# A change to a kernel

A Trainium2 kernel in raw Bass. Each change is traced through the code before it is run; then its result is given, and at the end why.

## The inputs

From the reference program:

~~~python
kernel_name = 'mk_seq_preln_d4_jaxref_r8_4e0b3b'
~~~

The reference program's inputs, by name, type and shape:

~~~text
L0_attn_x: float32 [16, 512, 128]
L0_attn_qkv_w: float32 [128, 384]
L0_attn_qkv_b: float32 [384]
L0_attn_out_w: float32 [128, 128]
L0_attn_out_b: float32 [128]
L0_attn_norm1_w: float32 [128]
L0_attn_norm2_w: float32 [128]
L0_attn_mlp_w1: float32 [128, 512]
L0_attn_mlp_b1: float32 [512]
L0_attn_mlp_w2: float32 [512, 128]
L0_attn_mlp_b2: float32 [128]
L0_ffn_W_r: float32 [128, 128]
L0_ffn_W_k: float32 [128, 128]
L0_ffn_W_v: float32 [128, 128]
L0_ffn_mu_r: float32 [128]
L0_ffn_mu_k: float32 [128]
L1_attn_Wq: float32 [128, 16, 64]
L1_attn_Wkv_down: float32 [128, 32]
L1_attn_Wk_up: float32 [32, 16, 64]
L1_attn_Wv_up: float32 [32, 16, 64]
L1_attn_Wout: float32 [16, 64, 128]
L1_ffn_router_w0: float32 [128, 32]
L1_ffn_wg0: float32 [32, 128, 64]
L1_ffn_wu0: float32 [32, 128, 64]
L1_ffn_wd0: float32 [32, 64, 128]
L1_ffn_router_w1: float32 [128, 32]
L1_ffn_wg1: float32 [32, 128, 64]
L1_ffn_wu1: float32 [32, 128, 64]
L1_ffn_wd1: float32 [32, 64, 128]
L2_attn_Wq: float32 [128, 128]
L2_attn_bq: float32 [128]
L2_attn_Wk: float32 [128, 128]
L2_attn_bk: float32 [128]
L2_attn_Wv: float32 [128, 128]
L2_attn_bv: float32 [128]
L2_attn_Wo: float32 [128, 128]
L2_attn_bo: float32 [128]
L2_ffn_router_w: float32 [8, 128]
L2_ffn_expert_weights: float32 [8, 128, 128]
L3_attn_norm_w: float32 [128]
L3_attn_in_proj_w: float32 [772, 128]
L3_attn_conv_w: float32 [512, 4]
L3_attn_conv_b: float32 [512]
L3_attn_dt_bias: float32 [4]
L3_attn_A_log: float32 [4]
L3_attn_D_param: float32 [4]
L3_attn_gate_w: float32 [256]
L3_attn_out_proj_w: float32 [128, 256]
L3_ffn_gamma1: float32 [128]
L3_ffn_Wq: float32 [128, 128]
L3_ffn_bq: float32 [128]
L3_ffn_Wdown: float32 [128, 64]
L3_ffn_bdown: float32 [64]
L3_ffn_Wup: float32 [64, 256]
L3_ffn_bup: float32 [256]
L3_ffn_Wo: float32 [128, 128]
L3_ffn_bo: float32 [128]
L3_ffn_gamma2: float32 [128]
L3_ffn_Wg: float32 [128, 8]
L3_ffn_bg: float32 [8]
L3_ffn_We: float32 [8, 128, 128]
~~~

## The kernel

This version passes the check below. Parts that the changes do not touch are left out, as marked.

~~~python
from contextlib import ExitStack
import numpy as np
import concourse.bass as bass
from concourse import mybir
ALU = mybir.AluOpType
ACT = mybir.ActivationFunctionType
AX = mybir.AxisListType.X
F32 = mybir.dt.float32
BF16 = mybir.dt.bfloat16
U32 = mybir.dt.uint32
I32 = mybir.dt.int32
SEQS, T, D = 16, 512, 128
TAPS = 4
PAD = TAPS - 1
P = 128
NT = T // P
PAIR = (0, 1)
H = 16
DH = D // H
# ... lines 20 to 26 left out
LAYERS = 8
GROUPS, CHOICES = 2, 2
SLOTS_OF_SEQ = CHOICES * NT * GROUPS
BLOCK = 2 * P
BLOCKS = SEQS * T * CHOICES // BLOCK + NE1
REGION = BLOCK + SEQS * T
# ... lines 33 to 37 left out
L1_ATTENTION, L1_EXPERTS, L2_ATTENTION = 2, 3, 4
def program(nc, dram, x_in, out, sorted_x, sorted_y, kept_x, routes, returns, starts):
    with ExitStack() as ctx:
        def sb(name, shape, dt=F32):
            return ctx.enter_context(nc.sbuf_tensor(name, shape, dt))
        def pair_sb(name, shape, dt=F32):
            return [sb(f"{name}{q}", shape, dt) for q in PAIR]
        resident = [name for name in dram if name not in SETUP_ONLY + EXPERTS_ONLY]
        W = {name: sb("w_" + name, list(dram[name].shape), dram[name].dtype)[:] for name in resident}
# ... lines 47 to 50 left out
        minus_half = sb("minus_half", [P, NT])
        X = pair_sb("x", [P, NT, D])
        A = pair_sb("a", [P, NT, D])
        B = pair_sb("b", [P, NT, D])
# ... lines 55 to 57 left out
        MV = pair_sb("mv", [P, NT, 2])
        BS = pair_sb("bs", [P, NT, 6])
        SSQ = pair_sb("ssq", [P, NT])
        RS = pair_sb("rs", [P, NT])
        VE = pair_sb("ve", [P, NT])
# ... lines 63 to 65 left out
        routed = sb("routed", [P, len(PAIR), 3 * SLOTS_OF_SEQ])
# ... lines 67 to 73 left out
        def cut(q, at, *shape):
            n = int(np.prod(shape))
            assert at + n <= 7168
            v = arena[q][:, at:at + n]
            names = " ".join("abc"[:len(shape)])
            kw = {k: s for k, s in zip("abc", shape)}
            return v.rearrange(f"p ({names}) -> p {names}", **kw) if len(shape) > 1 else v
        twin = [ctx.enter_context(nc.psum_tensor(f"twin{i}", [P, 2, 512], F32)) for i in range(4)]
        bank = [twin[i // 2][:, i % 2] for i in range(8)]
        def pb(q, b):
            return bank[4 * q + b]
# ... lines 85 to 87 left out
        for name in SETUP_ONLY:
            n = int(np.prod(dram[name].shape[1:]))
            W[name] = cut(0, at, *dram[name].shape[1:])
            at += n
        pool_of_signals = []
        class Signals(dict):
            def __missing__(self, name):
                if len(self) == len(pool_of_signals):
                    pool_of_signals.append(ctx.enter_context(nc.semaphore(f"signal{len(self)}")))
# ... lines 97 to 113 stand in the diff
                pool.memset(W["mo_wgu"][:, 0:len(PAIR) * NT * HG * HEAD_ROW], 0.0)
                for rows in spare:
# ... lines 116 to 119 left out
            def _(pe):
                pe.wait_ge(setup["weights_loaded"], 16 * len(loaded_first))
# ... lines 122 to 128 left out
                                     W["l1_wv_t"][o:o + HD1, c], W["l1_wout"][o:o + HD1, c],
                                     start=True, stop=True)
# ... lines 131 to 136 stand in the diff
                    dve.tensor_copy(aq[:, par], bank[par][:, 0:8 * LAT].rearrange("p (h c) -> p h c", c=LAT))
                for j in range(HG):
# ... lines 139 to 141 left out
                dve.wait_ge(setup["exp_a"], 1)
                dve.tensor_scalar(neg_a[:], neg_a[:], -1.0, None, ALU.mult)
            @block.scalar
            def _(act):
                act.wait_ge(setup["weights_loaded"], 16 * len(loaded_first))
                act.activation(neg_a[:], W["l3_alog"], ACT.Exp).then_inc(setup["exp_a"], 1)
                act.wait_ge(setup["zeros"], 1)
                for rows in sorted_x:
                    fronts = rows[0:NE1 * REGION].rearrange("(e r) d -> e r d", r=REGION)[:, 0:BLOCK]
                    act.dma_start(fronts.rearrange("e (p i) d -> p e (i d)", i=2),
                                  zeros[:].unsqueeze(1).broadcast_to([P, NE1, 2 * D])
                                  ).then_inc(setup["fronts_clear"], 16)
# ... lines 154 to 160 left out
        l0_k = [before(2 * of_seq + T * q, T) for q in PAIR]
        l0_cum = [before(2 * of_seq + 2 * T + 2 * T * q, 2 * T).rearrange("p (s t) -> p s t", s=2) for q in PAIR]
# ... lines 163 to 165 left out
        l0_qcs = [cut(q, 5120, 2, T) for q in PAIR]
        l0_st = [cut(q, 6144, NT - 1, 2 * P).rearrange("p c (s d) -> p c s d", s=2) for q in PAIR]
        l0_spare = [got[q][:].rearrange("p n d -> p (n d)") for q in PAIR]
        l0_q = [l0_spare[q][:, 1536:2048] for q in PAIR]
# ... lines 170 to 231 left out
        ex_in = [t[q][:].rearrange("p t d -> p (t d)") for t in (A, B, HR) for q in PAIR]
# ... lines 233 to 244 left out
        ex_start_i = flat[:, 2820:2824].bitcast(I32)
        ex_delta = flat[:, 2832:2896].rearrange("p (g e) -> p g e", g=GROUPS)
# ... lines 247 to 253 stand in the diff
            assert numbers == list(range(numbers[0], numbers[-1] + 1)), numbers
            nc.vector.sem_clear(range(numbers[0], numbers[-1] + 1))
# ... lines 256 to 259 left out
        def send_rows(pool, sg, numbers):
            for m in numbers:
                q, n = divmod(m, SLOTS_OF_SEQ)
                r = n % (NT * GROUPS)
                pool.indirect_dma_start(sorted_x[r % GROUPS],
                                        bass.IndirectOffsetOnAxis(ap=slot_of[:, q, n:n + 1], axis=0),
                                        normed[q][:, r // GROUPS], None).then_inc(sg["m_sent"], 16)
        def fetch_rows(pool, sg, numbers):
            for m in numbers:
                q, n = divmod(m, SLOTS_OF_SEQ)
                pool.indirect_dma_start(got[q][:, n], None, sorted_y,
                                        bass.IndirectOffsetOnAxis(ap=back[:, q, n:n + 1].bitcast(U32), axis=0)
                                        ).then_inc(sg["m_got"], 16)
        for first, last in PARTS:
            if first == L1_EXPERTS + 1:
                sg = Signals()
                with nc.Block(no_gpsimd_drain=True) as block:
                    @block.sync
                    def _(sp):
# ... lines 279 to 282 left out
                        sp.dma_start(kept_x[SEQS // 2], kept_x[0]).then_inc(sg["e_first_x"], 16)
# ... lines 284 to 291 left out
                        sp.wait_ge(setup["fronts_clear"], 16 * GROUPS)
# ... lines 293 to 399 left out
                    def _(dve):
                        chain = [0]
                        def done(ins):
                            chain[0] += 1
                            ins.then_inc(sg["dve_order"], 1)
                            dve.wait_ge(sg["dve_order"], chain[0])
# ... lines 406 to 472 left out
            with nc.Fori(0, SEQS // 2 if first < LAYERS else 1) as pair:
                sg = Signals()
# ... lines 475 to 494 stand in the diff
                                "b p c -> p (b c)")).then_inc(sg["m_back"], 16)
                        for q in PAIR if first <= L2_ATTENTION < last else ():
# ... lines 497 to 509 left out
                        for q in PAIR if last >= LAYERS else ():
                            dst = out[bass.ds(pair, 1), q].rearrange("b (t p) d -> p (b t) d", p=P)
                            sp.wait_ge(sg["layers_done"], q + 1)
                            sp.dma_start(dst, ht_x[q]).then_inc(sg["x_stored"], 16)
                        if last >= LAYERS:
                            sp.wait_ge(sg["x_stored"], 32)
                    @block.gpsimd
                    def _(pool):
# ... lines 518 to 531 left out
                        def l1_masks():
# ... lines 533 to 535 left out
                            def split(c):
# ... lines 537 to 542 left out
                                pool.tensor_tensor(rest[0], value, parts[:, :, :, 0],
                                                   ALU.subtract).then_inc(sg["l1_part"], 1)
# ... lines 545 to 547 left out
                                pool.tensor_tensor(rest[1], rest[0], parts[:, :, :, 1],
                                                   ALU.subtract).then_inc(sg["l1_part"], 1)
# ... lines 550 to 557 left out
                        def product(m):
# ... lines 559 to 562 left out
                            if phase == 0:
# ... lines 564 to 566 left out
                                shape = [P, H, H, DH]
                            else:
# ... lines 569 to 572 left out
                                shape = [P, H, DH, H]
                            pool.tensor_tensor(pr, left.broadcast_to(shape), right.broadcast_to(shape),
                                               ALU.mult).then_inc(sg["f_pool"], 1)
                        def finish_norms():
                            for q in PAIR:
# ... lines 578 to 581 left out
                                pool.tensor_tensor(rs, ve, minus_half[:], ALU.pow).then_inc(sg["f_rs"], 1)
# ... lines 583 to 586 left out
                        def l2_masks():
                            for c in range(QUARTETS):
# ... lines 589 to 594 left out
                        if first == L2_ATTENTION:
                            l2_clear()
                        if first == LAYERS:
                            for m in range(4 * NT):
                                product(m)
# ... lines 600 to 605 stand in the diff
                                        pool.wait_ge(sg["l3_xc"], m + 1)
                                        fetch_rows(pool, sg, (4 + m,))
# ... lines 608 to 610 left out
                                for q in PAIR:
                                    pool.wait_ge(sg["stats_ready"], n + 1)
                                    if kind[0] == "ln":
                                        pool.tensor_scalar(VE[q][:], MV[q][:, :, 1], 1.0, kind[1], ALU.mult,
                                                           ALU.add).then_inc(sg["var_eps"], 1)
                                    else:
                                        pool.tensor_scalar(VE[q][:], SSQ[q][:], 1.0 / kind[2], kind[1], ALU.mult,
                                                           ALU.add).then_inc(sg["var_eps"], 1)
                                    pool.wait_ge(sg["var_eps"], n + 1)
# ... lines 620 to 642 stand in the diff
                                    fetch_rows(pool, sg, (28 + 2 * of_layer, 29 + 2 * of_layer))
                            if layer == L1_ATTENTION:
                                l1_masks()
                            if layer == L2_ATTENTION:
# ... lines 647 to 650 left out
                            if layer == L2_ATTENTION + 1:
# ... lines 652 to 654 left out
                        if first <= L1_ATTENTION < last:
                            pool.wait_ge(sg["m_sent"], 16 * 2 * SLOTS_OF_SEQ)
                            forget(pool, sg["m_sent"])
                        if first <= L2_ATTENTION < last:
# ... lines 659 to 661 left out
                    def _(dve):
# ... lines 663 to 665 left out
                        def done(ins):
                            chain[0] += 1
                            ins.then_inc(sg["dve_order"], 1)
                            dve.wait_ge(sg["dve_order"], chain[0])
                        def rstd():
                            norm[0] += 1
                            dve.wait_ge(sg["rstd_ready"], norm[0])
                        def layernorm_stats(q):
                            for t in range(NT):
                                i = dve.bn_stats(BS[q][:, t], X[q][:, t])
                            done(i)
                            for t in range(NT):
                                i = dve.bn_aggr(MV[q][:, t], BS[q][:, t])
                            i.then_inc(sg["stats_ready"], 1)
                        def layernorm_apply(q, ready, into=A):
                            rstd()
                            for t in range(NT):
                                i = dve.tensor_scalar(into[q][:, t], X[q][:, t], MV[q][:, t, 0:1], RS[q][:, t:t + 1],
                                                      ALU.subtract, ALU.mult)
                            if ready:
                                i.then_inc(sg[ready], 1)
                            else:
                                done(i)
                        def rms_stats(q, src, sq):
                            done(dve.tensor_tensor(sq, src, src, ALU.mult))
                            dve.tensor_reduce(SSQ[q][:], sq, AX, ALU.add).then_inc(sg["stats_ready"], 1)
                        def rms_apply(q, src, dst, ready):
                            rstd()
                            for t in range(NT):
                                i = dve.tensor_scalar(dst[:, t], src[:, t], RS[q][:, t:t + 1], None, ALU.mult)
                            i.then_inc(sg[ready], 1)
                        def twin_attention(tag, beside):
# ... lines 698 to 714 left out
                            def divide(c):
                                if not 0 <= c < QUARTETS:
# ... lines 717 to 724 left out
                            def shift(c):
                                if not 0 <= c < QUARTETS:
# ... lines 727 to 731 left out
                            for c in range(-2, QUARTETS + 1):
                                for u in range(STEPS_OF):
                                    maxima(c + 2, u)
                                    beside(c, u)
                                    if tag == "l2" and u == 1:
                                        shift(c + 1)
# ... lines 738 to 751 stand in the diff
                                    if half == 0:
                                        dve.wait_ge(sg["l0_turn"], q + 1)
                                    kv = bank[KV_BANK[q][half]].rearrange("p (t d) -> p t d", t=2)
                                    bias = W["l0_bkv"].unsqueeze(1)
                                    dve.tensor_tensor(B[q][:, 2 * half:2 * half + 2], kv[:, :, 0:D],
                                                      bias[:, :, 0:D].broadcast_to([P, 2, D]), ALU.add)
                                    for u in range(2):
                                        i = dve.tensor_tensor(l0_vn[q][:, 2 * half + u],
# ... lines 760 to 763 left out
                            def weigh_lags(n):
# ... lines 765 to 767 left out
                                dve.tensor_tensor(l0_pt[n % len(l0_pt)].rearrange("p e (c t) -> p (e c) t", c=NT),
                                                  twin[n % 2][:].rearrange("p e (c t) -> p (e c) t", c=NT),
                                                  W["l0_mask"].unsqueeze(1).broadcast_to([P, 2 * NT, P]),
                                                  ALU.mult).then_inc(sg["l0_probt"], 1)
# ... lines 772 to 776 left out
                            def sum_keys(q):
                                dve.wait_ge(sg["l0_kc"], q + 1)
                                for s in range(2):
                                    dve.tensor_tensor_scan(l0_cum[q][:, s], l0_cum[q][:, s], W["l0_none"], 0.0, ALU.add,
                                                           ALU.add).then_inc(sg["l0_summed"], 1)
# ... lines 782 to 814 left out
                        def l0_channel_mix():
                            for q in PAIR:
                                layernorm_apply(q, "c_a")
                            for q in PAIR:
                                dve.wait_ge(sg["c_f"], q + 1)
                                for s in range(2):
                                    done(dve.tensor_scalar(l0_qcs[q][:, s], F[q][:, PAD - 1:PAD - 1 + T], one_minus_mu[:, s:s + 1], None,
                                                           ALU.mult))
                                    dve.scalar_tensor_tensor(l0_qcs[q][:, s], F[q][:, PAD:], W["l0f_mu"][:, s:s + 1],
                                                             l0_qcs[q][:, s], ALU.mult, ALU.add).then_inc(sg["c_x"], 1)
# ... lines 825 to 834 left out
                        def l1_attention():
# ... lines 836 to 852 left out
                            for q in PAIR:
                                dve.wait_ge(sg["l1_out_mm"], q + 1)
                                dve.tensor_tensor(X[q][:], X[q][:], pb3(q, 2), ALU.add).then_inc(sg["m_x"], 1)
# ... lines 856 to 865 left out
                        def top2_weights(q, lg, n_e, g):
# ... lines 867 to 869 left out
                            dve.tensor_tensor(w[:, 3, 0:g], m8[:, 0:g, 1], m8[:, 0:g, 0],
                                              ALU.subtract).then_inc(sg["top_shift"], 1)
# ... lines 872 to 891 left out
                        def l1_route():
# ... lines 893 to 898 left out
                            def choose(q):
# ... lines 900 to 902 left out
                                route = routed[:, q].rearrange("p (v k r) -> p v k r", v=3, k=CHOICES)
# ... lines 904 to 913 left out
                            def place(q):
                                route = routed[:, q].rearrange("p (v k r) -> p v k r", v=3, k=CHOICES)
# ... lines 916 to 922 left out
                                dve.tensor_reduce(route[:, 1, 0], mo_c[q], AX, ALU.add)
# ... lines 924 to 933 stand in the diff
                                for g in range(GROUPS):
                                    for t in range(NT):
                                        n = NT * GROUPS * k + GROUPS * t + g
                                        i = dve.scalar_tensor_tensor(
                                            X[q][:, t], got[q][:, n], back[:, q, SLOTS_OF_SEQ + n:SLOTS_OF_SEQ + n + 1],
                                            X[q][:, t], ALU.mult, ALU.add)
# ... lines 940 to 944 left out
                        def l2_attention():
                            for q in PAIR:
                                add_experts(q)
                                layernorm_stats(q)
                            for q in PAIR:
                                layernorm_apply(q, "l2_a")
# ... lines 951 to 978 left out
                            for q in PAIR:
# ... lines 980 to 982 left out
                                dve.tensor_tensor(X[q][:], X[q][:], pb3(q, 1), ALU.add).then_inc(sg["l2_added"], 1)
# ... lines 984 to 993 left out
                        def finish(with_experts=False):
# ... lines 995 to 1027 left out
                            def residual(q):
# ... lines 1029 to 1031 left out
                                dve.tensor_reduce(ht_norm[q][:, 0], B[q][:], AX, ALU.add).then_inc(sg["f_ssq"], 1)
# ... lines 1033 to 1039 left out
                            def gate(q):
# ... lines 1041 to 1045 left out
                                dve.tensor_tensor(lg, lg, red.unsqueeze(2).broadcast_to([P, NT, NE2]),
                                                  ALU.subtract).then_inc(sg["f_gate"], 1)
# ... lines 1048 to 1099 left out
                        def l3_mamba():
# ... lines 1101 to 1130 left out
                            for q in PAIR:
# ... lines 1132 to 1137 left out
                                dve.tensor_tensor(sm[:, 6], sm[:, 5], sm[:, 4], ALU.subtract).then_inc(sg["l3_dif"], 1)
# ... lines 1139 to 1188 left out
                            for q in PAIR:
                                done(dve.tensor_tensor(ma_y[q], ma_y[q], ma_z[q], ALU.mult))
                                done(dve.tensor_tensor(ma_xd[q], ma_y[q], ma_y[q], ALU.mult))
                                dve.tensor_reduce(SSQ[q][:], ma_xd[q], AX, ALU.add).then_inc(sg["stats_ready"], 1)
# ... lines 1193 to 1224 left out
                        def head_maxima(q):
# ... lines 1226 to 1229 left out
                            dve.tensor_tensor(sc, sc, red.unsqueeze(2).broadcast_to([P, NT * H, H]),
                                              ALU.subtract).then_inc(sg["f_sc"], 1)
# ... lines 1232 to 1258 left out
                    def _(act):
                        top = [0]
                        def to_f(q, wait, n, ready, scale=1.0, b=0):
                            act.wait_ge(sg[wait], n)
# ... lines 1263 to 1314 left out
                        def l0_attention():
# ... lines 1316 to 1318 left out
                            def take_key_rows(q):
                                act.wait_ge(sg["l0_k_mm"], q + 1)
                                act.activation(l0_k[q], bank[5], ACT.Relu, bias=W["l0_rows"][:, 0:1]).then_inc(sg["l0_k"], 1)
                            def take_query_rows(q):
# ... lines 1323 to 1326 left out
                                act.activation(l0_q[q], bank[4], ACT.Relu, bias=W["l0_rows"][:, 1:2]).then_inc(sg["l0_q"], 1)
# ... lines 1328 to 1355 left out
                        def l0_channel_mix():
# ... lines 1357 to 1361 left out
                            for q in PAIR:
                                act.wait_ge(sg["c_r_mm"], q + 1)
                                act.activation(B[q][:], pb3(q, 3), ACT.Tanh, scale=0.5).then_inc(sg["c_tanh"], 1)
# ... lines 1365 to 1413 left out
                        def l3_mamba():
# ... lines 1415 to 1422 left out
                            for q in PAIR:
# ... lines 1424 to 1436 left out
                                for half in range(2):
                                    act.wait_ge(sg["l3_z_mm"], 2 * q + half + 1)
# ... lines 1439 to 1462 left out
                        def l3_front():
# ... lines 1464 to 1466 left out
                            for q in PAIR:
                                act.activation(ht_x[q], X[q][:], ACT.Copy).then_inc(sg["f_x"], 1)
# ... lines 1469 to 1472 left out
                            for q in PAIR:
                                for half in range(2):
                                    act.wait_ge(sg["f_kv_mm"], NT * q + 2 * (half + 1))
# ... lines 1476 to 1501 left out
                        for layer in (l0_attention, l0_channel_mix, l1_attention, l1_route, l2_attention, l2_moe,
                                      l3_mamba, l3_front, finish_alone)[first:last]:
                            layer()
                    @block.tensor
                    def _(pe):
                        def keep_busy(into, *paces):
                            for signal, value in paces:
                                if signal:
                                    pe.wait_ge(sg[signal], value)
                                for _ in range(BUSY):
# ... lines 1512 to 1518 stand in the diff
                        def tokens_by(q, b, w, width):
# ... lines 1520 to 1523 left out
                        def twin_attention(tag, row_sets, of_value, beside):
                            def slot(kind, c, u):
                                n = SLOT[kind, c, u]
# ... lines 1527 to 1535 left out
                            def scores(c, u):
                                if not 0 <= c < QUARTETS:
# ... lines 1538 to 1596 left out
                            def sums(c, b):
# ... lines 1598 to 1600 left out
                                if b == 0:
                                    pe.wait_ge(sg["l1_max_rows"], min(c + 2, QUARTETS))
# ... lines 1603 to 1607 left out
                            def values(c, b):
# ... lines 1609 to 1614 left out
                                if (tag, c, b) == ("l1", 0, 0):
                                    pe.wait_ge(sg["l1_q"], QUARTETS)
# ... lines 1617 to 1634 left out
                            def spread_sums(c):
# ... lines 1636 to 1639 left out
                                pe.wait_ge(sg["l2_shifted"], min(c + 3, QUARTETS))
# ... lines 1641 to 1644 left out
                            for c in range(-2, QUARTETS + 1):
                                for u in range(STEPS_OF):
# ... lines 1647 to 1668 left out
                                    elif u == 3:
                                        spread_sums(c - 1)
# ... lines 1671 to 1679 stand in the diff
                                pe.wait_ge(sg["l0_f"], q + 1)
                                if q:
                                    pe.wait_ge(sg["l0_k"], q)
                                pe.matmul(bank[5], W["l0_wqkv"][:, D:2 * D], F[q][:, PAD:], start=True,
                                          stop=True).then_inc(sg["l0_k_mm"], 1)
                            def query_rows(q):
                                if q:
                                    pe.wait_ge(sg["l0_q"], q)
                                pe.matmul(bank[4], W["l0_wqkv"][:, 0:D], F[q][:, PAD:], start=True,
                                          stop=True).then_inc(sg["l0_q_mm"], 1)
                            def keys_values(q):
                                pe.wait_ge(sg["l0_f"], q + 1)
                                for half in range(2):
                                    for u in range(2):
                                        t = 2 * half + u
                                        i = pe.matmul(bank[KV_BANK[q][half]][:, u * 2 * D:(u + 1) * 2 * D],
# ... lines 1696 to 1698 left out
                            def scores(n):
                                c4, half = divmod(n, 2)
                                q, j = divmod(c4, HG)
                                if half == 0:
                                    pe.wait_ge(sg["l0_k"], q + 1)
# ... lines 1704 to 1706 left out
                                if n >= 2:
                                    pe.wait_ge(sg["l0_probt"], n - 1)
# ... lines 1709 to 1725 left out
                            def values(c4):
                                q, j = divmod(c4, HG)
                                pe.wait_ge(sg["l0_probt"], 2 * c4 + 2)
                                if j == 0:
                                    pe.wait_ge(sg["l0_k"], 2)
                                    pe.wait_ge(sg["l0_q"], q + 1)
# ... lines 1732 to 1739 left out
                                if j == HG - 1:
                                    pe.wait_ge(sg[f"l0_state_taken{q}"], NT - 1)
                                    pe.wait_ge(sg["l0_qcs"], q + 1)
# ... lines 1743 to 1748 left out
                            def norms(q):
                                pe.wait_ge(sg["l0_weights"], q + 1)
                                pe.wait_ge(sg[f"l0_state_taken{q}"], NT - 1)
                                for s in range(2):
                                    i = pe.matmul(bank[6 + q], W["l0_diag"], l0_cum[q][:, s], start=(s == 0), stop=(s == 1))
# ... lines 1754 to 1759 left out
                            for c4 in range(QUARTETS + 1):
                                if c4 < QUARTETS:
# ... lines 1762 to 1769 left out
                                if c4 in (HG, QUARTETS - 1):
                                    norms(c4 // (QUARTETS - 1))
                            for q in PAIR:
                                pe.wait_ge(sg["l0_ctx"], q + 1)
                                for t in range(NT):
# ... lines 1775 to 1781 stand in the diff
                                pe.wait_ge(sg["l0_f3"], q + 1)
                                for m in range(4):
# ... lines 1784 to 1787 left out
                            for q in PAIR:
                                pe.wait_ge(sg["l0_gelu"], 4 * (q + 1))
                                for t in range(NT):
                                    for m in range(4):
                                        i = pe.matmul(pb3(q, 1)[:, t], l0_gelu[q][:, m, t * P:(t + 1) * P],
                                                      W["l0_w2"][:, m], start=(m == 0), stop=(m == 3),
# ... lines 1794 to 1800 stand in the diff
                                pe.wait_ge(sg["c_x"], 2 * q + 2)
                                pe.matmul(pb(q, 2), W["l0f_wk"], l0_qcs[q][:, 1], start=True,
                                          stop=True).then_inc(sg["c_k_mm"], 1)
                                for t in range(NT):
                                    i = pe.matmul(pb3(q, 3)[:, t], l0_qcs[q][:, 0, t * P:(t + 1) * P], W["l0f_wr"],
# ... lines 1806 to 1813 left out
                        def l1_attention():
                            def turn_input(q):
                                pe.wait_ge(sg["l1_a"], q + 1)
                                for t in range(NT):
                                    i = pe.transpose(bank[6 + q][:, t * P:(t + 1) * P], A[q][:, t], ident)
# ... lines 1819 to 1832 left out
                            def beside(c, u):
# ... lines 1834 to 1856 left out
                                if (c, u) == (-1, 2):
                                    pe.wait_ge(sg["l1_q"], 6)
# ... lines 1859 to 1865 stand in the diff
                            queries(0)
                            queries(1)
# ... lines 1868 to 1880 left out
                        def l1_route():
                            for q in PAIR:
                                turn(q, normed[q], "m_a", q + 1, "m_turn")
# ... lines 1884 to 2104 left out
QUARTETS = len(PAIR) * HG
# ... lines 2106 to 2115 left out
STEPS_OF = 6
# ... lines 2117 to 2121 left out
def slots():
    order = [s for c in range(-2, QUARTETS) for u in range(STEPS_OF)
# ... lines 2124 to 2131 left out
def tables():
# ... lines 2133 to 2160 left out
    first = NE1 * REGION + P * (n // GROUPS)[None, :] + i[:, None]
# ... lines 2162 to 2167 left out
def kernel(**inputs):
# ... lines 2169 to 2222 left out
    a["l3f_wd"] = np.concatenate([g["L3_ffn_Wdown"], np.zeros((D, 1), np.float32)], 1)
    a["l3f_bd"] = np.concatenate([g["L3_ffn_bdown"], np.ones(1, np.float32)]).reshape(-1, 1)
    up = np.concatenate([g["L3_ffn_Wup"], g["L3_ffn_bup"].reshape(1, -1)])
# ... lines 2226 to 2228 left out
    a["l3f_we"] = g["L3_ffn_We"].transpose(1, 0, 2).reshape(D, -1)
    a = {k: np.ascontiguousarray(v) for k, v in a.items()}
# ... lines 2231 to 2238 stand in the diff
    routes = nc.dram_tensor("routes", (SEQS // 2, len(PAIR), P, 3 * SLOTS_OF_SEQ), F32).ap()
    returns = nc.dram_tensor("returns", (SEQS // 2 + 2, P, len(PAIR) * 2 * SLOTS_OF_SEQ), F32).ap()
    starts = nc.dram_tensor("starts", (BLOCKS, 2 * GROUPS), I32).ap()
    program(nc, dram, x_in, out, sorted_x, sorted_y, kept_x, routes, returns, starts)
    a["x_in"] = x
    return run(nc, [a], core_ids=[0]).results[0]["x_out"].reshape(SEQS, T, D)
~~~

## The check

Each version is built for the chip and then run in the instruction-level simulator with its race detector on. The run must end, and the outputs must be finite and agree with the reference within bounds. A version can fail by a data race, a semaphore race, a deadlock, NaN or inf, wrong values, a read of memory that it has not written, or a refusal by the build. The simulator fills memory that was never written with NaN and refuses most reads of bytes that still belong to an earlier tile.

## Change 1, to the kernel above

~~~diff
--- before.py
+++ after.py
@@ -97,17 +97,32 @@
                 self[name] = pool_of_signals[len(self)]
                 return self[name]
         setup = {name: ctx.enter_context(nc.semaphore(name)) for name in ("weights_loaded", "absorbed", "exp_a", "zeros",
-                                                                          "fronts_clear")}
+                                                                          "fronts_clear", "x_loaded", "half", "stats",
+                                                                          "var_eps", "rstd", "dve_order")}
         loaded_first = [name for name in dram if name not in EXPERTS_ONLY + LOADED_WITH_EXPERTS]
         with nc.Block() as block:
             @block.sync
             def _(sp):
+                for q in PAIR:
+                    sp.dma_start(X[q][:], x_in[0, q].rearrange("(t p) d -> p t d", p=P)).then_inc(setup["x_loaded"], 16)
                 for name in loaded_first:
                     sp.dma_start(W[name], dram[name]).then_inc(setup["weights_loaded"], 16)
                 sp.wait_ge(setup["weights_loaded"], 16 * len(loaded_first))
             @block.gpsimd
             def _(pool):
-                pool.memset(minus_half[:], -0.5)
+                pool.memset(minus_half[:], -0.5).then_inc(setup["half"], 1)
+                pool.wait_ge(setup["half"], 1)
+                for n in range(2 * len(PAIR)):
+                    q = n % len(PAIR)
+                    pool.wait_ge(setup["stats"], n + 1)
+                    if n < len(PAIR):
+                        pool.tensor_scalar(VE[q][:], MV[q][:, :, 1], 1.0, 1e-5, ALU.mult, ALU.add
+                                           ).then_inc(setup["var_eps"], 1)
+                    else:
+                        pool.tensor_scalar(VE[q][:], SSQ[q][:], 1.0 / D, 1e-6, ALU.mult, ALU.add
+                                           ).then_inc(setup["var_eps"], 1)
+                    pool.wait_ge(setup["var_eps"], n + 1)
+                    pool.tensor_tensor(RS[q][:], VE[q][:], minus_half[:], ALU.pow).then_inc(setup["rstd"], 1)
                 pool.memset(zeros[:], 0.0).then_inc(setup["zeros"], 1)
                 for q in PAIR:
                     pool.memset(normed[q], 0.0)
@@ -131,6 +146,31 @@
                 last.then_inc(setup["absorbed"], 1)
             @block.vector
             def _(dve):
+                order = [0]
+                def done(ins):
+                    order[0] += 1
+                    ins.then_inc(setup["dve_order"], 1)
+                    dve.wait_ge(setup["dve_order"], order[0])
+                dve.wait_ge(setup["x_loaded"], 16 * len(PAIR))
+                for q in PAIR:
+                    for t in range(NT):
+                        i = dve.bn_stats(BS[q][:, t], X[q][:, t])
+                    done(i)
+                    for t in range(NT):
+                        i = dve.bn_aggr(MV[q][:, t], BS[q][:, t])
+                    i.then_inc(setup["stats"], 1)
+                for q in PAIR:
+                    dve.wait_ge(setup["rstd"], q + 1)
+                    for t in range(NT):
+                        i = dve.tensor_scalar(A[q][:, t], X[q][:, t], MV[q][:, t, 0:1], RS[q][:, t:t + 1], ALU.subtract,
+                                              ALU.mult)
+                    done(i)
+                    done(dve.tensor_tensor(B[q][:], A[q][:], A[q][:], ALU.mult))
+                    dve.tensor_reduce(SSQ[q][:], B[q][:], AX, ALU.add).then_inc(setup["stats"], 1)
+                for q in PAIR:
+                    dve.wait_ge(setup["rstd"], len(PAIR) + q + 1)
+                    for t in range(NT):
+                        dve.tensor_scalar(B[q][:, t], A[q][:, t], RS[q][:, t:t + 1], None, ALU.mult)
                 dve.wait_ge(setup["absorbed"], 1)
                 aq = absorbed_q[:].rearrange("p g (k two c) -> p two (g k) c", k=2, two=2)
                 for par in range(2):
@@ -247,7 +287,7 @@
         ex_found = flat[:, 2896:2912]
         ident, ident_b = W["ident"], W["ident_b"]
         LN = ("ln", 1e-5)
-        norms_of_layer = [[LN, ("rms", 1e-6, D), ("rms", 1e-6, D)], [LN], [LN], [LN], [LN], [LN],
+        norms_of_layer = [[("rms", 1e-6, D)], [LN], [LN], [LN, LN, ("rms", 1e-6, D)], [LN], [LN],
                           [LN, ("rms", 1e-5, D), ("rms", 1e-5, DI)], [LN, ("rms", 1e-6, D)]]
         def clear_signals():
             numbers = sorted(s.num for s in pool_of_signals)
@@ -475,20 +515,21 @@
                 with nc.Block(no_gpsimd_drain=True) as block:
                     @block.sync
                     def _(sp):
-                        for q in PAIR if first < LAYERS else ():
-                            src = (x_in[bass.ds(pair, 1), q] if first == 0 else kept_x[bass.ds(pair + 1, 1), q]
-                                   ).rearrange("b (t p) d -> p (b t) d", p=P)
-                            sp.dma_start(X[q][:], src).then_inc(sg[f"x_loaded{q}"], 16)
                         if first <= L1_EXPERTS < last:
                             for q in PAIR:
                                 sp.wait_ge(sg["m_x"], q + 1)
                                 dst = kept_x[bass.ds(pair, 1), q].rearrange("b (t p) d -> p (b t) d", p=P)
-                                sp.dma_start(dst, X[q][:]).then_inc(sg["m_kept"], 16)
+                                sp.dma_start(dst, X[q][:]).then_inc(sg[f"m_kept{q}"], 16)
+                            for q in PAIR:
+                                src = x_in[bass.ds(pair + 1, 1), q].rearrange("b (t p) d -> p (b t) d", p=P)
+                                sp.wait_ge(sg[f"m_kept{q}"], 16)
+                                sp.wait_ge(sg["m_a"], q + 1)
+                                sp.dma_start(X[q][:], src).then_inc(sg[f"x_loaded{q}"], 16)
                             for q in PAIR:
                                 sp.wait_ge(sg["m_routed"], q + 1)
                                 dst = routes[bass.ds(pair, 1), q].rearrange("b p c -> p (b c)")
-                                sp.dma_start(dst, routed[:, q]).then_inc(sg["m_kept"], 16)
-                            sp.wait_ge(sg["m_kept"], 16 * 2 * len(PAIR))
+                                sp.dma_start(dst, routed[:, q]).then_inc(sg["m_kept_routes"], 16)
+                            sp.wait_ge(sg["m_kept_routes"], 16 * len(PAIR))
                         if first == L1_EXPERTS + 1:
                             sp.wait_ge(sg["m_added"], len(PAIR))
                             sp.dma_start(back[:].rearrange("p q c -> p (q c)"), returns[bass.ds(pair + 2, 1)].rearrange(
@@ -600,6 +641,23 @@
                             finish_norms()
                         n = 0
                         for layer in range(first, min(last, LAYERS)):
+                            if layer == 0:
+                                for q in PAIR:
+                                    pool.wait_ge(sg["l0_k"], q + 1)
+                                    pool.tensor_tensor(l0_cum[q], l0_k[q].unsqueeze(1).broadcast_to([P, 2, T]),
+                                                       W["l0_cs_feat"], ALU.mult).then_inc(sg["l0_kc"], 1)
+                                    pool.wait_ge(sg["l0_q"], q + 1)
+                                    pool.tensor_tensor(l0_qcs[q], l0_q[q].unsqueeze(1).broadcast_to([P, 2, T]),
+                                                       W["l0_cs_feat"], ALU.mult).then_inc(sg["l0_qcs"], 1)
+                                for m in range(2 * QUARTETS):
+                                    if m in (4, 8):
+                                        q = m // 4 - 1
+                                        pool.wait_ge(sg["l0_summed"], 2 * (q + 1))
+                                        pool.wait_ge(sg["l0_qcs"], q + 1)
+                                        pool.tensor_tensor(l0_cum[q], l0_cum[q], l0_qcs[q],
+                                                           ALU.mult).then_inc(sg["l0_weights"], 1)
+                                    pool.wait_ge(sg["l0_probt"], m + 1)
+                                    send_rows(pool, sg, (m,))
                             for of_layer, kind in enumerate(norms_of_layer[layer]):
                                 if (layer, of_layer) == (LAYERS - 2, 2):
                                     for m in range(4 * len(PAIR)):
@@ -620,23 +678,6 @@
                                     pool.tensor_tensor(RS[q][:], VE[q][:], minus_half[:],
                                                        ALU.pow).then_inc(sg["rstd_ready"], 1)
                                     n += 1
-                                if (layer, of_layer) == (0, 1):
-                                    for q in PAIR:
-                                        pool.wait_ge(sg["l0_k"], q + 1)
-                                        pool.tensor_tensor(l0_cum[q], l0_k[q].unsqueeze(1).broadcast_to([P, 2, T]),
-                                                           W["l0_cs_feat"], ALU.mult).then_inc(sg["l0_kc"], 1)
-                                        pool.wait_ge(sg["l0_q"], q + 1)
-                                        pool.tensor_tensor(l0_qcs[q], l0_q[q].unsqueeze(1).broadcast_to([P, 2, T]),
-                                                           W["l0_cs_feat"], ALU.mult).then_inc(sg["l0_qcs"], 1)
-                                    for m in range(2 * QUARTETS):
-                                        if m in (4, 8):
-                                            q = m // 4 - 1
-                                            pool.wait_ge(sg["l0_summed"], 2 * (q + 1))
-                                            pool.wait_ge(sg["l0_qcs"], q + 1)
-                                            pool.tensor_tensor(l0_cum[q], l0_cum[q], l0_qcs[q],
-                                                               ALU.mult).then_inc(sg["l0_weights"], 1)
-                                        pool.wait_ge(sg["l0_probt"], m + 1)
-                                        send_rows(pool, sg, (m,))
                                 if (layer, of_layer) == (LAYERS - 2, 0):
                                     fetch_rows(pool, sg, (2, 3))
                                 if layer == LAYERS - 1:
@@ -738,14 +779,6 @@
                                     if u == (2 if tag == "l1" else 5):
                                         divide(c - 1)
                         def l0_attention():
-                            for q in PAIR:
-                                dve.wait_ge(sg[f"x_loaded{q}"], 16)
-                                layernorm_stats(q)
-                            for q in PAIR:
-                                layernorm_apply(q, None)
-                                rms_stats(q, A[q][:], B[q][:])
-                            for q in PAIR:
-                                rms_apply(q, A[q], B[q], "l0_b")
                             def take_keys_values(q):
                                 for half in range(2):
                                     dve.wait_ge(sg["l0_kv_mm"], 2 * q + half + 1)
@@ -924,10 +957,20 @@
                                 dve.tensor_reduce(route[:, 1, 1], mo_t[q], AX, ALU.add).then_inc(sg["m_routed"], 1)
                                 dve.wait_ge(sg["m_routed"], q + 1)
                                 done(dve.tensor_copy(slot_of[:, q], routed[:, q, SLOTS_OF_SEQ:2 * SLOTS_OF_SEQ]))
+                            def next_rows(q):
+                                layernorm_apply(q, None)
+                                rms_stats(q, A[q][:], B[q][:])
+                            for q in PAIR:
+                                dve.wait_ge(sg[f"x_loaded{q}"], 16)
+                                layernorm_stats(q)
                             choose(0)
+                            next_rows(0)
                             choose(1)
+                            next_rows(1)
                             place(0)
+                            rms_apply(0, A[0], B[0], "l0_b")
                             place(1)
+                            rms_apply(1, A[1], B[1], "l0_b")
                         def add_experts(q):
                             dve.wait_ge(sg[f"x_loaded{q}"], 16)
                             for k in range(CHOICES):
@@ -1512,7 +1555,8 @@
                                     pe.matmul(into, ident_b, ident_b.unsqueeze(1).broadcast_to([P, NT, P]), start=True,
                                               stop=True, skip_group_check=True)
                         def turn(q, src, wait, n, ready, b=0):
-                            pe.wait_ge(sg[wait], n)
+                            if wait:
+                                pe.wait_ge(sg[wait], n)
                             for t in range(NT):
                                 i = pe.transpose(pb(q, b)[:, t * P:(t + 1) * P], src[:, t], ident)
                             i.then_inc(sg[ready], 1)
@@ -1671,9 +1715,8 @@
                                     elif u == 4:
                                         values(c, 0)
                         def l0_attention():
-                            keep_busy(pb(0, 0), ("stats_ready", 2), ("stats_ready", 3), ("stats_ready", 4))
-                            for q in PAIR:
-                                turn(q, B[q], "l0_b", q + 1, "l0_turn", b=3 * q)
+                            for q in PAIR:
+                                turn(q, B[q], None, 0, "l0_turn", b=3 * q)
                             def rows_of(g):
                                 return slice(LAT * g, LAT * (g + 1))
                             def key_rows(q):
@@ -1775,7 +1818,7 @@
                                     i = pe.matmul(pb3(q, 1)[:, t], l0_y[q][:, t * P:(t + 1) * P], W["l0_wo"], start=True,
                                                   stop=True)
                                 i.then_inc(sg["l0_out_mm"], 1)
-                            keep_busy(pb(0, 0), (None, 0), ("stats_ready", 5), ("stats_ready", 6))
+                            keep_busy(pb(0, 0), (None, 0), ("stats_ready", 1), ("stats_ready", 2))
                             for q in PAIR:
                                 turn(q, B[q], "l0_b2", q + 1, "l0_turn3")
                             for q in PAIR:
@@ -1794,7 +1837,7 @@
                                                       skip_group_check=True)
                                 i.then_inc(sg["l0_mlp_mm"], 1)
                         def l0_channel_mix():
-                            keep_busy(pb(0, 0), ("stats_ready", 7), ("stats_ready", 8))
+                            keep_busy(pb(0, 0), ("stats_ready", 3), ("stats_ready", 4))
                             for q in PAIR:
                                 turn(q, A[q], "c_a", q + 1, "c_turn")
                             for q in PAIR:
@@ -1859,7 +1902,7 @@
                                 if (c, u) == (-1, 3):
                                     pe.wait_ge(sg["l1_q"], 7)
                                     queries(7)
-                            keep_busy(bank[6], ("stats_ready", 9), ("stats_ready", 10))
+                            keep_busy(bank[6], ("stats_ready", 5), ("stats_ready", 6))
                             turn_input(0)
                             latents(0)
                             latent_values(0)
@@ -2231,8 +2274,9 @@
     nc = bacc.Bacc("TRN2", target_bir_lowering=False, num_devices=1)
     dram = {k: nc.dram_tensor(k, v.shape, mybir.dt.from_np(v.dtype), kind="ExternalInput").ap() for k, v in a.items()}
     x = np.ascontiguousarray(g["L0_attn_x"]).reshape(SEQS // 2, 2, T, D)
+    out = nc.dram_tensor("x_out", x.shape, F32, kind="ExternalOutput").ap()
+    x = np.concatenate([x, x[0:1]])
     x_in = nc.dram_tensor("x_in", x.shape, F32, kind="ExternalInput").ap()
-    out = nc.dram_tensor("x_out", x.shape, F32, kind="ExternalOutput").ap()
     sorted_x = [nc.dram_tensor(f"sorted_x{i}", (NE1 * REGION + SPARE, D), F32).ap() for i in range(GROUPS)]
     sorted_y = nc.dram_tensor("sorted_y", (GROUPS * BLOCKS * BLOCK, D), F32).ap()
     kept_x = nc.dram_tensor("kept_x", (SEQS // 2 + 1, len(PAIR), T, D), F32).ap()
~~~

### Trace

1. Hunks in order.
   - Setup: six new semaphores. SP loads X[0], X[1] from `x_in[0, q]`. Pool computes VE and RS, four turns.
   - Setup DVE: layernorm and rms over X, A, B, MV, BS, SSQ, ending in B[q].
   - `norms_of_layer`: layer 0 goes from three norms to one, layer 3 from one to three.
   - Loop SP: the load of X at the head of each pair is removed for all parts. Inside `if first <= L1_EXPERTS < last` a load from `x_in[pair + 1]` appears. `m_kept` splits into `m_kept0`, `m_kept1` and `m_kept_routes`.
   - Pool: the layer 0 key/query products and `send_rows` move ahead of the norm loop.
   - DVE: layer 0's head is removed from `l0_attention`; `next_rows` and `rms_apply` are added to `l1_route`.
   - PE: `turn` may skip its wait; the `keep_busy` thresholds drop.
   - Host: `x_in` grows to nine pairs, and `out` keeps eight.

2. Setup chain. DVE waits `x_loaded` 32, the full count of two loads of 16. Stats for q=0 and 1 give `stats` 1 and 2. Pool at n=0 waits 1, writes VE[0], waits `var_eps` 1, writes RS[0], `rstd` 1. DVE applies q=0 at `rstd` 1, closes A with `done`, squares into B, closes that with `done`, and reduces to SSQ[0] with `stats` 3. Could Pool at n=2 overwrite RS[0] while DVE reads it? `stats` 3 comes after the `done` on the A writes, so that read has ended. At the final apply DVE waits `rstd` 3 and 4, and each follows the reduce that read B. The Pool operands are SBUF fp32, legal there. `minus_half` is guarded by `half`. The setup Block's end separates the last B writes from the loop.

3. Norm counts in the first part. The printed code has `SEQS // 2` trips for a part below LAYERS, and layers 0 to 3 belong to the part that starts at 0. Layer 0 takes stats 1, 2; layer 1 takes 3, 4; layer 2 takes 5, 6; layer 3 takes 7 to 12. PE now waits for 1, 2, then 3, 4, then 5, 6, which agrees. In `l1_route` DVE makes stats 9 and 10, `next_rows(0)` needs rstd 9 and makes 11, `next_rows(1)` needs 10 and makes 12, and the two `rms_apply` calls need 11 and 12. Pool's layer 3 list is LN, LN, rms, with n from 6 to 11: matching counts and matching kinds.

4. Is X safe to overwrite in that part? SP waits `m_kept{q}` 16, so the store to `kept_x` has read X fully, and `m_a` q+1, so the layernorm has read X. One DMA per semaphore makes 16 a full completion. On the last trip, pair 7 reads `x_in[8]`, which exists through `np.concatenate([x, x[0:1]])`. Splitting the route stores onto `m_kept_routes` with a wait of 32 also counts correctly.

5. Moved Pool block. `l0_kc`, `l0_qcs` and `l0_weights` depend on `l0_k`, `l0_q`, `l0_summed` and `l0_probt`, none of which needs the removed first two norms. The following rms norm still waits stats 1 and 2. No cycle shows. PE's unguarded `turn(q, B[q], None, ...)` reads B from before the Block. DVE's B overwrite in `take_keys_values` still waits `l0_turn` q+1. Whether `choose` and `place` use A or B lies in left-out lines.

6. Now the removed block, and the waits that went with it. The old code was `for q in PAIR if first < LAYERS else ():` with source `x_in[...] if first == 0 else kept_x[bass.ds(pair + 1, 1), q]` and `.then_inc(sg[f"x_loaded{q}"], 16)`. It served two kinds of part: the one with first 0, and the later ones below LAYERS. The waits on `x_loaded{q}` were in `l0_attention`, now removed, and in `add_experts`: `dve.wait_ge(sg[f"x_loaded{q}"], 16)`, unchanged. `l2_attention` calls `add_experts(q)` as its first act.

7. Which part runs `l2_attention`? The code tests `first == L1_EXPERTS + 1` and `first == L2_ATTENTION`, both 4, so a part begins at 4. Its setting is confirmed by `kept_x[SEQS // 2], kept_x[0]`, copied so that trip 7 could read index 8. Nothing printed now reads `kept_x[pair + 1]`.

8. Does the new load supply it? It stands under `if first <= L1_EXPERTS < last`; with first = 4 the test 4 <= 3 is false. The next branch, `if first == L1_EXPERTS + 1`, holds `sp.wait_ge(sg["m_added"], len(PAIR))` and the load of `back`. So that branch itself waits on DVE's progress.

9. Could another increment exist in left-out lines, such as 497 to 509? Those lines are unchanged. In the former code one load per q met a wait of 16; a second DMA in flight on the same name would have left that wait meetable by either DMA, which the passing check argues against. Could a value be left from the first part? `sg = Signals()` is made anew and maps names by order of first use onto the pool. `clear_signals` clears the whole pool by number; where it is called is left out, but the same thresholds starting from 1 on each trip require a clear per trip. Nothing raises the semaphore of `x_loaded0`.

10. Following it: in part 4, trip 0, DVE enters `l2_attention`, q=0, and waits for 16 on a semaphore at 0. It never reaches the expert sum, so `m_added` stays 0, SP waits for 2, PE waits for 1, Pool waits for `stats_ready` 1, and ACT waits behind `l2_a`. All engines stop.

11. Weighing. The first part's counts, overwrites and bounds close as far as the printed lines show, with hidden aliases of A and B unseen. The missing producer of `x_loaded{q}` in the part starting at 4 is certain on every schedule, at its first trip. Even if the wait were somehow met, X would hold x_in rows or expert scratch rather than `kept_x`, hence wrong values. The forecast is a hang at the DVE wait in `add_experts`.

Verdict before the run: it deadlocks (chance of passing: 3 in 100).

### Result

The version deadlocked.

~~~text
DeadlockException: Deadlock detected!
simulate(): machine quiescent with 67 timeline(s) still parked — deadlock:
  core 0 I-11030: parked on SemWait { wait: SyncWait { sync_type: semaphore, id: 128, ant_name: Some("signal17"), wait_mode: sem_ge_imm, wait_value: Some(1), wait_reg: None }, receive_overhead_ns: 35 }
  core 0 I-11346: parked on SemWait { wait: SyncWait { sync_type: semaphore, id: 143, ant_name: Some("signal32"), wait_mode: sem_ge_imm, wait_value: Some(16), wait_reg: None }, receive_overhead_ns: 7 }
[cut]
~~~

## Trying a fix

Steps 6 to 10 found this. The cut message gives `signal32` value 16, likely `x_loaded0` in `add_experts`; `signal17` value 1 is a separate, unnamed wait. The part starting at 4 needs its own `kept_x[pair + 1]` load, placed at the loop head because `m_added` depends on it.

~~~diff
--- before.py
+++ after.py
@@ -516,4 +516,7 @@
                     @block.sync
                     def _(sp):
+                        for q in PAIR if L1_EXPERTS < first < LAYERS else ():
+                            src = kept_x[bass.ds(pair + 1, 1), q].rearrange("b (t p) d -> p (b t) d", p=P)
+                            sp.dma_start(X[q][:], src).then_inc(sg[f"x_loaded{q}"], 16)
                         if first <= L1_EXPERTS < last:
                             for q in PAIR:
~~~

Each `x_loaded{q}` in the part starting at 4 again receives 16 from one load of the former rows, before SP waits for `m_added`. The part starting at 0 keeps its prefetch and gets no second increment. No semaphore or memory is added. The remaining risk is a fault the hang hid: `choose` or `place` in left-out lines may use A or B as scratch while `next_rows` holds values there. The printed counts close, so a pass is likelier. Chance of passing: 77 in 100.

The patched version passed the check.

The run confirms that the restored load ends the deadlock and that the first part's prefetch passes with it; it was not run on a chip. The patch cures the fault: the part starting at 4 regains its increments and its `kept_x` rows. It gives back the removal of the head load for that part only, and keeps the setup work and the prefetch. That `signal32` is `x_loaded0` was a guess, marked as likely.

## Why change 1 failed

The rule comes from the code: a wait whose count no instruction supplies never ends. Before the change, `for q in PAIR if first < LAYERS else ():` protected the wait in `add_experts`, since it gave every part below LAYERS its own load and increment.

The Trainium skill's page on debugging hangs lists unsatisfiable semaphore waits as a cause, so a chip would hang too (not run).

The trace in hindsight. Steps 6 to 8 decided it: the removed load served two kinds of part, and the new guard covers only the first. The recount of step 3 holds: layer 3 takes `stats_ready` 7 to 12 with n from 6 to 11.

Step 4's claim that `m_a` ends the reads of X, step 9's clear on each trip, and step 10's remarks that `m_added` is raised only after the expert sum, that PE waits for `m_added` 1 and that ACT waits behind `l2_a` rest on left-out lines. So do step 10's remark that Pool has reached its wait for `stats_ready` 1, since the body of `l2_clear` is left out, step 11's "expert scratch" in X, and the upper bounds of the parts, since `PARTS` is not printed. The deadlock bears out step 9's view that no hidden line raises the semaphore, if `signal32` is `x_loaded0`. The pass of the patched version settles step 5's doubt about A and B for the simulator only.

To carry over. When a load shared by several program parts is moved under a narrower condition, evaluate the old and new conditions for every part, and for each part that lost the load find its remaining waits on that load's semaphore and its reads of that buffer.
